# Filler transposes on the tensor engine at the end of the QKV phase and in the first step of the attention phase

A Trainium2 kernel in raw Bass, reviewed for correctness before it was run.

## The reference

~~~python
import numpy as np
import jax
import jax.numpy as jnp
def _softmax(x, axis=-1):
    return jax.nn.softmax(x, axis=axis)
def _gelu(x):
    return jax.nn.gelu(x, approximate=True)
def _silu(x):
    return jax.nn.silu(x)
def _sigmoid(x):
    return jax.nn.sigmoid(x)
def _layernorm(x, axis=-1, eps=1e-05):
    m = jnp.mean(x, axis=axis, keepdims=True)
    v = jnp.var(x, axis=axis, keepdims=True)
    return (x - m) / jnp.sqrt(v + eps)
def _scatter_add(tgt, idx, src, axis=0):
    return tgt.at[idx].add(src)
def _segment_sum(src, seg, n):
    return jax.ops.segment_sum(src, seg, n)
kernel_name = 'mk_cond_seq_d1_seqx_r2_b22e02'
def setup_inputs(seed: int=0):
    np.random.seed(seed)
    _w = jnp.asarray
    def _rec_inputs():
        import jax
        import jax.numpy as jnp
        _rk = jax.random.key(seed)
        x = 1.648e-05 + 1 * jax.random.normal(jax.random.fold_in(_rk, 1), (2, 2048, 576), jnp.float32)
        _lenS = 2048 - jax.random.randint(jax.random.fold_in(_rk, 7), (2,), 0, max(1, 2048 // 4) + 1, jnp.int32)
        _lenS2 = 2048 - jax.random.randint(jax.random.fold_in(_rk, 8), (2,), 0, max(1, 2048 // 4) + 1, jnp.int32)
        cond_1152 = 0.00914911 + 1.00357 * jax.random.normal(jax.random.fold_in(_rk, 11), (2, 576), jnp.float32)
        return (x, cond_1152)
    x, cond_1152 = _rec_inputs()
    def _L0_cond_setup():
        import jax, jax.numpy as jnp
        import numpy as np
        B, L, C = (8, 512, 576)
        H = 16
        D = C // H
        FF = int(C * 4.0)
        EPS = 1e-06
        def _layernorm(x):
            mu = jnp.mean(x, axis=-1, keepdims=True)
            var = jnp.mean(jnp.square(x - mu), axis=-1, keepdims=True)
            return (x - mu) * jax.lax.rsqrt(var + EPS)
        def _modulate(x, shift, scale):
            return x * (1.0 + scale) + shift
        def _attention(h, W_qkv, b_qkv, W_proj, b_proj):
            b, l, c = h.shape
            qkv = h @ W_qkv + b_qkv
            qkv = qkv.reshape(b, l, 3, H, D)
            q, k, v = (qkv[:, :, 0], qkv[:, :, 1], qkv[:, :, 2])
            scale = D ** (-0.5)
            scores = jnp.einsum('blhd,bmhd->bhlm', q * scale, k)
            attn = jax.nn.softmax(scores, axis=-1)
            o = jnp.einsum('bhlm,bmhd->blhd', attn, v).reshape(b, l, c)
            return o @ W_proj + b_proj
        key = jax.random.key(seed)
        ks = jax.random.split(key, 12)
        s = 0.02
        return {'x': jax.random.normal(ks[0], (B, L, C), jnp.float32), 'c': jax.random.normal(ks[1], (B, 1, C), jnp.float32), 'W_qkv': jax.random.normal(ks[2], (C, 3 * C), jnp.float32) * s, 'b_qkv': jnp.zeros((3 * C,), jnp.float32), 'W_proj': jax.random.normal(ks[3], (C, C), jnp.float32) * s, 'b_proj': jnp.zeros((C,), jnp.float32), 'W_fc1': jax.random.normal(ks[4], (C, FF), jnp.float32) * s, 'b_fc1': jnp.zeros((FF,), jnp.float32), 'W_fc2': jax.random.normal(ks[5], (FF, C), jnp.float32) * s, 'b_fc2': jnp.zeros((C,), jnp.float32), 'W_ada': jax.random.normal(ks[6], (C, 6 * C), jnp.float32) * s, 'b_ada': jnp.zeros((6 * C,), jnp.float32)}
    _L0_cond_all = _L0_cond_setup()
    _L0_cond_in = {k: v for k, v in _L0_cond_all.items() if k in ('W_qkv', 'b_qkv', 'W_proj', 'b_proj', 'W_fc1', 'b_fc1', 'W_fc2', 'b_fc2', 'W_ada', 'b_ada')}
    del _L0_cond_all
    return {'x': x, 'cond_1152': cond_1152, 'L0_cond_W_qkv': _L0_cond_in['W_qkv'], 'L0_cond_b_qkv': _L0_cond_in['b_qkv'], 'L0_cond_W_proj': _L0_cond_in['W_proj'], 'L0_cond_b_proj': _L0_cond_in['b_proj'], 'L0_cond_W_fc1': _L0_cond_in['W_fc1'], 'L0_cond_b_fc1': _L0_cond_in['b_fc1'], 'L0_cond_W_fc2': _L0_cond_in['W_fc2'], 'L0_cond_b_fc2': _L0_cond_in['b_fc2'], 'L0_cond_W_ada': _L0_cond_in['W_ada'], 'L0_cond_b_ada': _L0_cond_in['b_ada']}
def reference(x, cond_1152, L0_cond_W_qkv, L0_cond_b_qkv, L0_cond_W_proj, L0_cond_b_proj, L0_cond_W_fc1, L0_cond_b_fc1, L0_cond_W_fc2, L0_cond_b_fc2, L0_cond_W_ada, L0_cond_b_ada):
    import jax
    import jax.numpy as jnp
    def _L0_cond_ref(x, c, W_qkv, b_qkv, W_proj, b_proj, W_fc1, b_fc1, W_fc2, b_fc2, W_ada, b_ada):
        import jax, jax.numpy as jnp
        import numpy as np
        B, L, C = (8, 512, 576)
        H = 16
        D = C // H
        FF = int(C * 4.0)
        EPS = 1e-06
        def _layernorm(x):
            mu = jnp.mean(x, axis=-1, keepdims=True)
            var = jnp.mean(jnp.square(x - mu), axis=-1, keepdims=True)
            return (x - mu) * jax.lax.rsqrt(var + EPS)
        def _modulate(x, shift, scale):
            return x * (1.0 + scale) + shift
        def _attention(h, W_qkv, b_qkv, W_proj, b_proj):
            b, l, c = h.shape
            qkv = h @ W_qkv + b_qkv
            qkv = qkv.reshape(b, l, 3, H, D)
            q, k, v = (qkv[:, :, 0], qkv[:, :, 1], qkv[:, :, 2])
            scale = D ** (-0.5)
            scores = jnp.einsum('blhd,bmhd->bhlm', q * scale, k)
            attn = jax.nn.softmax(scores, axis=-1)
            o = jnp.einsum('bhlm,bmhd->blhd', attn, v).reshape(b, l, c)
            return o @ W_proj + b_proj
        ada = jax.nn.silu(c) @ W_ada + b_ada
        shift_msa, scale_msa, gate_msa, shift_mlp, scale_mlp, gate_mlp = jnp.split(ada, 6, axis=-1)
        h = _modulate(_layernorm(x), shift_msa, scale_msa)
        x = x + gate_msa * _attention(h, W_qkv, b_qkv, W_proj, b_proj)
        h = _modulate(_layernorm(x), shift_mlp, scale_mlp)
        mlp = jax.nn.gelu(h @ W_fc1 + b_fc1, approximate=True) @ W_fc2 + b_fc2
        x = x + gate_mlp * mlp
        return x
    x = _L0_cond_ref(x, cond_1152[:, None, :], L0_cond_W_qkv, L0_cond_b_qkv, L0_cond_W_proj, L0_cond_b_proj, L0_cond_W_fc1, L0_cond_b_fc1, L0_cond_W_fc2, L0_cond_b_fc2, L0_cond_W_ada, L0_cond_b_ada)
    return x
_drawn_inputs = setup_inputs
def setup_inputs(seed=0):
    import zlib
    import numpy as np
    out = dict(_drawn_inputs(seed))
    spreads = {'L0_cond_b_qkv': (0.0, 0.61),
     'L0_cond_b_proj': (0.0, 0.1),
     'L0_cond_b_fc1': (0.0, 0.426),
     'L0_cond_b_fc2': (0.0, 0.271),
     'L0_cond_b_ada': (0.0, 0.1)}
    factors = {}
    for name, (base, spread) in spreads.items():
        noise = np.random.default_rng([zlib.crc32(name.encode()), seed]).standard_normal(out[name].shape)
        drawn = base * np.exp(spread * noise) if base else spread * noise
        out[name] = jnp.asarray(drawn.astype(out[name].dtype))
    for name, factor in factors.items():
        out[name] = (out[name] * factor).astype(out[name].dtype)
    return out
~~~

## The kernel before

This version passed the check below.

Parts that the change does not touch are left out, as marked.

~~~python
from contextlib import ExitStack
import numpy as np
import concourse.bass as bass
from concourse import mybir
F = mybir.dt.float32
R = mybir.dt.float32r
ALU = mybir.AluOpType
ACT = mybir.ActivationFunctionType
AX = mybir.AxisListType
B = 2
L = 2048
C = 576
H = 16
D = 36
FF = 2304
T = B * L
EPS = 1e-6
SCALE = float(D) ** -0.5
CH = 512
NCH = T // CH
HCH = NCH // 2
KT = 5
NF = 2 * C // 128
HALF = C // 2
VW = D + 1
NH = B * H
LK = L // 2
ROWS = 46
UQ = 8
# ... lines 30 to 43 left out
class Scope:
    def __init__(self, nc, ctx, tag, top, side="left"):
        self.nc, self.ctx, self.tag, self.top, self.side = nc, ctx, tag, top, side
    def sb(self, name, shape, dt=F):
        return self.ctx.enter_context(self.nc.sbuf_tensor(f"{self.tag}_{name}", shape, dt, side=self.side))
    def ps(self, name, shape):
        return self.ctx.enter_context(self.nc.psum_tensor(f"{self.tag}_{name}", shape, F))
    def sem(self, name):
        return self.top.enter_context(self.nc.semaphore(f"{self.tag}_s_{name}"))
# ... lines 53 to 199 left out
class Ahead:
    def __init__(self, S, hh, hl, b1, new, kf):
# ... lines 202 to 206 left out
        G = FF // 6
# ... lines 208 to 252 left out
def program(nc, x, cond, W_qkv, b_qkv, W_proj, b_proj, W_fc1, b_fc1, W_fc2, b_fc2, W_ada, b_ada, out):
    xf = x.rearrange("b l c -> (b l) c")
    of = out.rearrange("b l c -> (b l) c")
    def dram(name, shape):
        return nc.dram_tensor(name, shape, F, kind="Internal").ap()
# ... lines 258 to 270 left out
    with ExitStack() as top:
        P = Scope(nc, top, "g", top)
        ident = P.sb("ident", [128, 128])
        adaT = P.sb("adaT", [128, 6, KT, 2])
        eps = P.sb("eps", [128, 1])
        bq = P.sb("bq", [128, NF])
        sc = P.sb("sc", [128, KT, 2])
        with ExitStack() as late:
            with ExitStack() as both:
                Q = Scope(nc, both, "q", top)
# ... lines 281 to 289 left out
                with ExitStack() as ctx:
                    tile = phase_qkv(nc, Scope(nc, ctx, "a", top), ident, adaT, eps, bq, sc, qs0, ks0, qb0, hh0, lo0,
                                     mx, gd, xf, cond, W_ada, b_ada, W_qkv, b_qkv, qkh, qkl, vd)
                E = Scope(nc, late, "e", top, "right")
# ... lines 294 to 296 left out
                with ExitStack() as ctx:
                    U = Scope(nc, ctx, "w", top)
                    stg, gt, w1 = [U.sb(f"stg{i}", [128, C]) for i in range(2)], U.sb("gt", [128, 2, C]), GatedWeights(U, 1)
                Z = Scope(nc, both, "z", top)
# ... lines 301 to 303 left out
                with ExitStack() as last:
                    W = Prefetch(Scope(nc, last, "w", top), stg, gt, [w0, w1], ah0, al0)
                    with ExitStack() as ctx:
                        rest = phase_attention(nc, Scope(nc, ctx, "b", top), W, tile, ident, qs0, ks0, qb0, k1, mx,
                                               gd, md, W_proj, b_proj, xf, qkh, qkl, vd, ot, sm, rm)
                    N = Ahead(Scope(nc, late, "n", top, "right"), [hh0, ah0], [lo0, al0],
                              mx[:, :, :].rearrange("p q k -> p (q k)")[:, 0:FF // 128], new, kf)
                    with ExitStack() as ctx:
                        phase_proj(nc, Scope(nc, ctx, "c", top), W, rest, first, N, ident, ks0, adaT, eps, xf, ot, sm, rm,
                                   W_fc1, b_fc1, hth, htl, hw, y1)
                with ExitStack() as ctx:
                    phase_mlp(nc, Scope(nc, ctx, "d", top), first, N, gd, hth, htl, hw, y1, y2, of, W_fc1, b_fc1, W_fc2,
                              b_fc2)
def phase_qkv(nc, A, ident, adaT, eps, bq, sc, qs0, ks0, qb0, hh0, lo0, mx, gd, xf, cond, W_ada,
              b_ada, W_qkv, b_qkv, qkh, qkl, vd):
    VS = (2, 3, 4, 5)
    UN = NF + 8
# ... lines 321 to 356 left out
    s_x, s_wq, s_wv = A.sems("x", 2), A.sems("wq", KT), A.sems("wv", KT)
    s_cond, s_ident, s_cz = A.sem("cond"), A.sem("ident"), A.sem("cz")
    s_ct, s_sc, s_am0, s_row0 = A.sem("ct"), A.sem("sc"), A.sem("am0"), A.sem("row0")
    s_vhi, s_vlo, s_qhi, s_qlo = A.sem("vhi"), A.sem("vlo"), A.sem("qhi"), A.sem("qlo")
# ... lines 361 to 373 left out
    V, QK = slice(2 * C, 3 * C), slice(0, 2 * C)
# ... lines 375 to 526 left out
    def tensor(e):
        def prepare(c, n):
# ... lines 529 to 535 left out
            for t in range(4):
                ins = e.transpose(pt[i % 2][:, t * 128:t * 128 + 128], xn[:, t, kt * 128:kt * 128 + 128], ident[:, :])
            ins.then_inc(s_tp, 1)
        def modulation(vi, p):
# ... lines 540 to 547 left out
                    n = 128 if kt < 4 else 64
                    for j in range(2):
                        ins = e.matmul(sp[j][64 * j:64 * j + 2, 0:HALF], sc[0:n, kt, :],
                                       wa[0:n, kt, j * HALF:(j + 1) * HALF], start=kt == 0, stop=kt == KT - 1)
                ins.then_inc(s_am, 1)
            elif p == 9 and v in (3, 4):
                e.wait_ge(s_row, 3 * vi + 3)
                for kt in range(KT):
                    ins = e.transpose(sp[0][:, kt * 2:kt * 2 + 2], row[:, kt * 128:kt * 128 + 128], ident[0:2, 0:2])
                ins.then_inc(s_tr, 1)
        def score_max(n):
            qb, k = n // 2, n % 2
            if n == 0:
                e.wait_ge(s_row, 12)
                e.wait_ge(s_q0, 128)
                e.wait_ge(s_hf, KT * NCH)
            queries, keys = slice(qb * 128, qb * 128 + 128), slice(k * 512, k * 512 + 512)
            for a in range(2):
                r = slice(64 * a, 64 * a + D)
                if n > 1:
                    e.wait_ge(s_mx, 2 * n - 3 + a)
                e.matmul((pt if n % 2 else sp)[a][:, :], qs0[r, queries], ks0[r, keys], start=True, stop=True).then_inc(s_s, 1)
        def max_rows():
            e.wait_ge(s_nm, 1)
            e.wait_ge(s_mx, 4 * UQ)
            e.transpose(sp[0][0:4, 0:128], nm[:, :], ident[:, :]).then_inc(s_mt, 1)
        def product(c, u, pairs, out):
            n = c * UN + u
            if n:
                e.wait_ge(s_lo, KT * (c + 1))
            if n >= 4:
                evacuated(e, n - 4)
            for k, (w, a) in enumerate(pairs):
                if n == 8 and k % 3 == 0:
                    e.wait_ge(s_qhi, k // 3 + 1)
                    e.wait_ge(s_qlo, k // 3 + 1)
                ins = e.matmul(out, w, a, start=k == 0, stop=k == 13)
            ins.then_inc(s_mm, 1)
        def first_products():
            pairs = [passes_t(wh, wl, wm, wr, hh[0], lo[0], slice(2 * C + u % 2 * HALF, 2 * C + (u % 2 + 1) * HALF),
                              slice(u // 2 * 128, u // 2 * 128 + 128)) for u in range(4)]
            for kt in range(KT):
                if kt == 0:
                    idle(8)
                e.wait_ge(s_hh, kt + 1)
                e.wait_ge(s_vhi, kt + 1)
                e.wait_ge(s_vlo, kt + 1)
                if kt == 4:
                    e.wait_ge(s_lo, KT)
                for u in range(4):
                    for k in (3 * kt, 3 * kt + 1):
                        w, a = pairs[u][k]
                        ins = e.matmul(pm[u][:, 0:HALF], w, a, start=k == 0, stop=k == 13)
                    if kt == KT - 1:
                        ins.then_inc(s_mm, 1)
                if kt < 3:
                    prepare(0, 7 + kt)
                if kt < 4:
                    e.wait_ge(s_lo, kt + 1)
                    for u in range(4):
                        w, a = pairs[u][3 * kt + 2]
                        e.matmul(pm[u][:, 0:HALF], w, a, start=False, stop=False)
        def idle(n):
            for _ in range(n):
                e.transpose(sp[1][:, 0:128], ident[:, :], ident[:, :])
        def first_modulation():
            for kt in range(KT):
                if kt == 1:
                    idle(12)
                n = 128 if kt < 4 else 65
                e.wait_ge(s_wq[kt], 16 if kt < 4 else 32)
                for j in (0, 2, 1, 3):
                    r = 64 * (j // 2)
                    ins = e.matmul(pm[j][r:r + 2, 0:HALF], sc[0:n, kt, :], wa0[kt][0:n, j * HALF:(j + 1) * HALF],
                                   start=kt == 0, stop=kt == KT - 1)
            ins.then_inc(s_am0, 1)
        def turn_modulation():
            e.wait_ge(s_row0, 7)
            for kt in range(KT):
                ins = e.transpose(sp[0][:, kt * 66:kt * 66 + 66], row0[:, kt * 128:kt * 128 + 128], ident[0:66, 0:66])
            ins.then_inc(s_am0, 1)
        e.wait_ge(s_ident, 2)
        idle(8)
        e.wait_ge(s_cond, 16)
        for kt in range(KT):
            ins = e.transpose(cT[:, kt, :], row[:, kt * 128:kt * 128 + 128], ident[0:2, 0:2])
        ins.then_inc(s_ct, 1)
        idle(8)
        e.wait_ge(s_sc, 5)
        first_modulation()
        e.wait_ge(s_ident, 3)
        for n in range(7):
            prepare(0, n)
        turn_modulation()
        for c in range(NCH):
            h, l = hh[c % 2], lo[c % 2]
            for k, (kind, n) in enumerate(steps(c)):
                if kind == "qk":
                    vi, p = mod_step(c, n)
                    if vi is not None:
                        modulation(vi, p)
                for m in maxima(c, kind, n):
                    score_max(m)
                if (c, kind, n) == (NCH - 1, "qk", 5):
                    max_rows()
                if (c, kind, n) == (0, "v", 0):
                    first_products()
                elif (c, kind, n) == (0, "v", 1):
                    pass
                elif kind == "qk":
                    product(c, 8 + n, passes(wh, wl, wm, wr, h, l, slice(n * 128, n * 128 + 128), slice(0, CH)),
                            pm[(c * UN + 8 + n) % 4][:, :])
                else:
                    for n2 in range(2):
                        u = 2 * n + n2
                        product(c, u, passes_t(wh, wl, wm, wr, h, l, slice(2 * C + n2 * HALF, 2 * C + (n2 + 1) * HALF),
                                               slice(n * 128, n * 128 + 128)), pm[(c * UN + u) % 4][:, 0:HALF])
                if c + 1 < NCH:
                    for p in step(c, k):
                        prepare(c + 1, p)
    def vector(e):
        def prepare(c, n):
            i = c % 2
            if n < 2:
                e.wait_ge(s_x[i], 16 * (c // 2 + 1))
                if c:
                    e.wait_ge(s_tp, KT * c)
                for t in range(2 * n, 2 * n + 2):
                    for g in range(2):
                        e.bn_stats(st[:, t, g, :], xin[i][:, t, g * HALF:(g + 1) * HALF]).then_inc(s_bn, 1)
            if n == 1:
                for t in range(4):
                    e.wait_ge(s_bn, 8 * c + 2 * t + 2)
                    e.bn_aggr(mv[:, t, :], st[:, t, :, :]).then_inc(s_st, 1)
                e.wait_ge(s_sd, c + 1)
                e.reciprocal(rs[:, :], sd[:, :]).then_inc(s_rs, 1)
            elif n in (2, 3):
                e.wait_ge(s_rs, c + 1)
                for t in range(2 * n - 4, 2 * n - 2):
                    for a, z, d in ((0, C, 0), (512, C, C)):
                        ins = e.tensor_scalar(xn[:, t, d:d + z - a], xin[i][:, t, a:z], mv[:, t, 0:1], rs[:, t:t + 1],
                                              ALU.subtract, ALU.mult)
                if n == 3:
                    ins.then_inc(s_xn, 1)
            elif 5 <= n < 10:
                kt = n - 5
                k = c * KT + kt
                j = k % 2
                e.wait_ge(s_hf, k + 1)
                if c > 1:
                    e.wait_ge(s_mm, UN * (c - 1))
                if k > 2:
                    e.tensor_copy(hh[i][:, kt, :], hf[j][:, :]).then_inc(s_hh, 1)
                e.wait_ge(s_hh, k + 1)
                if kt < 4:
                    e.tensor_tensor(lo[i][:, kt, :], hf[j][:, :], hh[i][:, kt, :].bitcast(F), ALU.subtract).then_inc(
                        s_lo, 1)
                else:
                    e.tensor_tensor(hh[i][64:128, kt, :], hf[j][64:128, :], hh[i][64:128, kt, :].bitcast(F),
                                    ALU.subtract).then_inc(s_lo, 1)
        def modulation(vi, p):
            v = VS[vi]
            if p == 3:
                e.wait_ge(s_am, vi + 1)
                e.wait_ge(s_bad, 32 * (vi + 1))
                if vi == 1:
                    e.wait_ge(s_gd, 16)
                elif vi > 1:
                    e.wait_ge(s_tr, vi - 1)
                for j in range(2):
                    e.tensor_tensor(row[:, j * HALF:(j + 1) * HALF], sp[j][64 * j:64 * j + 2, 0:HALF],
                                    bad[:, j * HALF:(j + 1) * HALF], ALU.add).then_inc(s_row, 1)
                e.wait_ge(s_row, 3 * vi + 2)
                e.tensor_copy(row[:, C:640], row[:, 512:C]).then_inc(s_row, 1)
            elif p == 9 and v in (3, 4):
                e.wait_ge(s_tr, vi)
                e.tensor_scalar(adaT[:, v, :, :].rearrange("p k b -> p (k b)"), sp[0][:, 0:10],
                                1.0 if v == 4 else 0.0, None, ALU.add).then_inc(s_ad, 1)
        def first_modulation():
            e.wait_ge(s_am0, 1)
            e.wait_ge(s_row0, 1)
            for j in range(2):
                e.tensor_copy(row0[0:2, j * HALF:(j + 1) * HALF], pm[j][0:2, 0:HALF]).then_inc(s_row0, 1)
            e.tensor_copy(row0[0:2, C:640], pm[1][0:2, HALF - 64:HALF]).then_inc(s_row0, 1)
            e.wait_ge(s_am0, 2)
            turned = sp[0][:, 0:66 * KT].rearrange("p (k r) -> p k r", r=66)
            for v in range(2):
                e.tensor_scalar(adaT[:, v, :, :], turned[:, :, 64 * v:64 * v + 2], 1.0 if v else 0.0, None,
                                ALU.add).then_inc(s_row0, 1)
        e.memset(row[:, C:640], 0.0).then_inc(s_cz, 1)
        e.memset(eps[:, :], EPS).then_inc(s_cz, 1)
        e.memset(row0[:, :], 0.0).then_inc(s_row0, 1)
        e.wait_ge(s_sc, 1)
        e.tensor_scalar(e1[:, :, :], ex[:, :, :], 1.0, None, ALU.add).then_inc(s_sc, 1)
        e.wait_ge(s_sc, 2)
        e.reciprocal(rc[:, :, :], e1[:, :, :]).then_inc(s_sc, 1)
        e.wait_ge(s_sc, 3)
        e.wait_ge(s_ct, 1)
        e.tensor_tensor(sc[:, :, :], cT[:, :, :], rc[:, :, :], ALU.mult).then_inc(s_sc, 1)
        e.wait_ge(s_sc, 4)
        e.memset(sc[64:65, 4, :], 1.0).then_inc(s_sc, 1)
        for n in range(5):
            prepare(0, n)
        first_modulation()
        for kt in range(KT):
            low(e, kt, V, sv, s_vhi, s_vlo)
            prepare(0, 5 + kt)
        for c in range(NCH):
            for k, (kind, n) in enumerate(steps(c)):
                if kind == "qk":
                    vi, p = mod_step(c, n)
                    if vi is not None:
                        modulation(vi, p)
                for m in maxima(c, kind, n):
                    for a in range(2):
                        e.wait_ge(s_s, 2 * m + a + 1)
                        k4 = m % 2 * 2 + a
                        e.tensor_reduce(mx[:, m // 2, k4:k4 + 1], (pt if m % 2 else sp)[a][:, :], AX.X, ALU.max).then_inc(
                            s_mx, 1)
                if (c, kind, n) == (NCH - 1, "qk", 4):
                    e.wait_ge(s_mx, 4 * UQ)
                    e.tensor_reduce(nm[:, :], mx[:, 0:4, :], AX.X, ALU.max, negate=True).then_inc(s_nm, 1)
                elif (c, kind, n) == (NCH - 1, "qk", 6):
                    e.wait_ge(s_mt, 1)
                    e.tensor_copy(mh[:, :], sp[0][0:4, 0:128]).then_inc(s_mh, 1)
                    e.wait_ge(s_mh, 1)
                    e.tensor_tensor(ml[:, :], sp[0][0:4, 0:128], mh[:, :].bitcast(F), ALU.subtract).then_inc(s_mh, 1)
                if kind == "qk" and not last(c, kind, n):
                    ft, j = c * NF + n, n % 2
                    e.wait_ge(s_tf, ft + 1)
                    e.tensor_tensor(tl[j][:, :], tf[j][:, :], th[j][:, :].bitcast(F), ALU.subtract).then_inc(s_tl, 1)
                elif kind == "v":
                    for n2 in range(2):
                        u = 2 * n + n2
                        e.wait_ge(s_mm, c * UN + u + 1)
                        if n2 == 0:
                            if c == 0 and n == 0:
                                e.wait_ge(s_bv, 32)
                            if n == 0 and c > 1:
                                e.wait_ge(s_vo[c % 2], 16 * (c // 2))
                        e.tensor_tensor(vx[c % 2][:, n2 * H // 2:(n2 + 1) * H // 2, n, 0:D],
# ... lines 789 to 850 left out
    def gpsimd(e):
        def ones(i):
            e.memset(vx[i][:, :, :, D:D + 1].rearrange("p h t o -> p (h t) o"), 1.0).then_inc(s_on, 1)
        e.memset(ident[:, :], 0.0).then_inc(s_ident, 1)
        e.wait_ge(s_ident, 1)
        e.affine_select(out=ident[:, :], in_=ident[:, :], compare_op=ALU.not_equal, fill=1.0, base=0,
                        pattern=[[-1, 128]], channel_multiplier=1).then_inc(s_ident, 1)
        e.wait_ge(s_ident, 2)
# ... lines 859 to 874 left out
def phase_attention(nc, A, W, tile, ident, qs0, ks0, qb0, k1, mx, gd, md, W_proj, b_proj, xf, qkh, qkl, vd,
                    ot, sm, rm):
    NB = 2
    NP = 8
    G = NH * 32
    NHB = G // 2
    NBLK = G // 8
    W0 = 24
    LAST = NHB // 2 - 8
    THERE = 2 * UQ
# ... lines 885 to 893 left out
    oc = W.oc
    ring = [A.ps(f"st{i}", [128, 512]) for i in range(3)]
    op = A.ps("op", [128, 512])
    ring += [A.ps(f"st{i}", [128, 512]) for i in range(3, 7)]
    (s_qa, s_qb), s_m, s_v, s_o = A.sems("qk", 2), A.sems("m", NB), A.sems("v", 2), W.s_o
    s_one = A.sem("one")
# ... lines 900 to 908 left out
    todo = THERE
    for hb in range(NHB + 1):
        s = Step()
        s.hb, s.last = hb, None
        s.b = hb // 2 if hb % 2 == 0 else None
        s.late = plan[-1].last if plan else 1
        s.units, s.scores = [], []
        for kind in ("mx", "st", "st", "mx"):
            if kind == "st" and hb < NHB:
                x = 4 * hb + 2 * len(s.scores)
                s.scores.append((x, use("st", x), use("st", x + 1)))
            elif kind == "mx" and todo < 32 * NH:
# ... lines 921 to 925 left out
        s.ready = s.b - LAST - 1 if s.b is not None and LAST < s.b <= LAST + KT else None
        s.now = hb - 1 if hb else None
        s.block = (hb - 5) // 4 if hb > 4 and hb % 4 == 1 else None
        s.sums = (hb - 7) // 4 if hb > 6 and hb % 4 == 3 else None
        s.summed = (hb - 11) // 4 if hb > 10 and hb % 4 == 3 else None
        s.inverse = (hb - 12) // 4 if hb > 11 and hb % 4 == 0 else None
        s.inverted = (hb - 14) // 4 if hb > 13 and hb % 4 == 2 else None
        s.divide = (hb - 16) // 4 if hb > 15 and hb % 4 == 0 else None
        s.over = (hb - 17) // 4 if hb > 16 and hb % 4 == 1 else None
        plan.append(s)
    def bank(k):
        return ring[k % 7]
    def bank_free(e, k):
        if k > 6:
# ... lines 940 to 952 left out
            e.wait_ge(s_m[h % NB], 64 * (4 * (h // NB) + u + (h % NB)))
    def weight(b):
        j, r = divmod(b - W0, 4) if b is not None else (-1, 0)
        return divmod(j, KT) if 0 <= j < 2 * KT and r == 0 else (None, None)
    def before(s, n):
        return None if s.b is None else s.b - n
    def sync(e):
        def load(h, rows, q, k, sem):
            i, b, hd = h % NB, h // H, h % H
            if h == 1:
                e.wait_ge(s_one, 1)
            else:
                e.wait_ge(s_st, 64 * (h - 1))
            if h == H:
                tile.stored(e)
            loaded(e, h - 1, sem)
            for dst, r, src, f0, n, t, w in rows(q[i], k[i], qkh, qkl, hd * D, C + hd * D, b * L):
                e.dma_start(dst[r:r + n, :].bitcast(F), src[f0:f0 + n, t:t + w]).then_inc(sem, 16)
        def load_v(h):
            if h > 1:
                e.wait_ge(s_pv, 32 * (h - 1))
            e.dma_start(vs[h % 2][:, :, :].rearrange("p k d -> p (k d)"), vd[h, :, :]).then_inc(s_v[h % 2], 16)
        def max_rows(p):
            h, u = divmod(p, 4)
            for j, m in enumerate((mh, ml)):
                e.wait_ge(s_mh, 2 * p - 1 + j)
                e.dma_start(md[j, :, :], m[:, :].bitcast(F)).then_inc(s_md, 16)
            e.wait_ge(s_md, 32 * p)
            for j in range(2):
                for r in (ROWS - 2 + j, 64 + ROWS - 2 + j):
                    e.dma_start(qb[h % NB][r:r + 1, u * 512:u * 512 + 512].bitcast(F),
                                md[j, :, :].rearrange("(b c) t -> c b t", b=4)[0:4, :, :]).then_inc(s_m[h % NB], 16)
        load_v(0)
        for b in range(2):
            e.dma_start(W.gt[:, b, :], gd[0, b, :].partition_broadcast(128)).then_inc(W.s_bc, 16)
            e.dma_start(W.gb[:, b, :], b_proj.partition_broadcast(128)).then_inc(W.s_bc, 16)
        tile.store(e, qkh, qkl)
        for s in plan:
            i, kt = weight(s.b)
            if i is not None:
                if i == 1 and kt < 2:
                    e.wait_ge(W.w[0].lo, KT)
                W.w[i].load(e, kt, W.stg, W_proj)
            if s.late is not None:
                max_rows(s.late)
            if s.inverse is not None:
                W.inverse_out(e, s.inverse, rm)
            if s.hb < NHB:
                h, r = divmod(s.hb, 16)
                if r == 0 and h + 1 < NH:
                    load(h + 1, rows_a, qa, ka, s_qa)
                if r == 8 and h + 1 < NH:
                    load(h + 1, rows_b, qb, kb, s_qb)
                if r == 4 and h + 1 < NH:
                    load_v(h + 1)
            if s.over is not None:
                W.store(e, s.over, ot)
            if s.block is not None:
                W.sums_out(e, s.block, sm)
            if s.sums is not None:
                W.sums_in(e, s.sums, sm)
            if s.inverted is not None:
                W.inverse_in(e, s.inverted, rm)
            if s.b == LAST - 2:
                for i in range(2):
                    e.wait_ge(s_o[i], 16 * NBLK // 4)
                W.load_tokens(e, 0, W.oi, ot)
            elif s.b == LAST + 1:
                W.load_x(e, 0, W.x1, xf)
        e.wait_ge(s_qa, 128 * (NH - 1))
        e.wait_ge(s_qb, 128 * (NH - 1))
        for i in range(NB):
            e.wait_ge(s_m[i], 64 * (4 * NH // NB - 1 + i))
        for i in range(2):
            e.wait_ge(s_v[i], 16 * NH // 2)
        e.wait_ge(W.s_a[0], 48)
        e.wait_ge(W.s_x[0], 16)
        e.wait_ge(W.s_bc, 64)
        e.wait_ge(W.s_sr, 16 * (NBLK - 1))
        e.wait_ge(W.s_rb, 16 * (NBLK - 3))
        for w in W.w:
            w.loaded(e)
    def tensor(e):
        def score_max(n, *slots):
            h, k = divmod(n, 32)
            q, c, i = k // 2, k % 2, h % NB
            queries, keys = slice(q * 128, q * 128 + 128), slice(c * 512, c * 512 + 512)
            if k == 0:
                loaded(e, h, s_qa)
            for a in range(2):
                r = slice(64 * a, 64 * a + D)
                bank_free(e, slots[a])
                e.matmul(bank(slots[a])[:, :], qa[i][r, queries], ka[i][r, keys], start=True, stop=True).then_inc(s_s, 1)
        def scores_t(x, *slots):
            h, p, j = x // 64, x // 16, x % 16 // 2
            i = h % NB
            if j == 0:
                loaded(e, h, s_qb)
                rows_there(e, p)
            keys, queries = slice(j * 128, j * 128 + 128), slice(p % 4 * 512, p % 4 * 512 + 512)
            for a in range(2):
                r = slice(64 * a, 64 * a + 64)
                bank_free(e, slots[a])
                e.matmul(bank(slots[a])[:, :], ka[i][r, keys], qa[i][r, queries], start=True, stop=False)
            for a in range(2):
                r = slice(64 * a, 64 * a + ROWS)
                e.matmul(bank(slots[a])[:, :], kb[i][r, keys], qb[i][r, queries], start=False, stop=True).then_inc(s_st, 1)
        def products(g):
            h, blk, j = g // 32, g // 8, g % 8
            if g % 32 == 0:
                e.wait_ge(s_v[h % 2], 16 * (h // 2 + 1))
            if g == 0:
                e.wait_ge(tile.s_tf, NCH * NF)
            elif j == 0:
                e.wait_ge(s_oa, 2 * blk)
            e.wait_ge(s_p, 2 * g + 2)
            for a in range(2):
                ins = e.matmul(op[64 * a:64 * a + VW, :], vs[h % 2][:, j + 8 * a, :],
                               pt[g % NP][:, a * 512:a * 512 + 512], start=j == 0, stop=j == 7)
            ins.then_inc(s_pv, 1)
        for s in plan:
            for u in s.units[0:1]:
                score_max(*u)
            for x in s.scores:
                scores_t(*x)
            for u in s.units[1:2]:
                score_max(*u)
            if s.now is not None:
                products(2 * s.now)
                products(2 * s.now + 1)
    def vector(e):
        def score_max(n, *slots):
            p, k = n // UQ, n % 32
            if p > 4:
                e.wait_ge(s_nm, p - 3)
            m, c = 2 * (n - THERE), k % 2
            for a in (0, 1) if c else (1, 0):
                src = bank(slots[a])[:, :]
                if c or a:
                    e.wait_ge(s_s, m + a + 1)
                else:
                    e.wait_ge(s_cp, m // 4 + 1)
                    src = early[:, :]
                col = 2 * c + a
                e.tensor_reduce(mx[:, k // 2, col:col + 1], src, AX.X, ALU.max).then_inc(s_mx, 1)
        def row_max(p):
            e.wait_ge(s_nm, p)
            if p > 1:
                e.wait_ge(s_mx, 2 * (UQ * (p + 1) - THERE))
                e.wait_ge(s_mt, p - 1)
            q = p % 4 * 4
            e.tensor_reduce(nm[:, 0:4], mx[:, q:q + 4, :], AX.X, ALU.max, negate=True).then_inc(s_nm, 1)
            e.wait_ge(s_nm, p + 1)
            if p > 1:
                e.wait_ge(s_mh, 2 * p - 2)
            e.transpose(nt[:, :], nm[:, :]).then_inc(s_mt, 1)
            e.wait_ge(s_mt, p)
            rows_there(e, p - 1)
            e.tensor_copy(mh[:, :], nt[:, :]).then_inc(s_mh, 1)
            e.wait_ge(s_mh, 2 * p - 1)
            e.tensor_tensor(ml[:, :], nt[:, :], mh[:, :].bitcast(F), ALU.subtract).then_inc(s_mh, 1)
        e.memset(nm[:, :], 0.0).then_inc(s_nm, 1)
        row_max(1)
        for s in plan:
            if s.block is not None:
                i = s.block % 2
                e.wait_ge(s_pv, 8 * (s.block + 1))
                if s.block > 1:
                    e.wait_ge(s_oc, s.block - 1)
                e.tensor_copy(oa[i][:, :], op[64:64 + VW, :]).then_inc(s_oa, 1)
                e.tensor_copy(ob[i][:, :], op[0:VW, :]).then_inc(s_oa, 1)
            if s.hb == 0:
                tile.low(e)
            for u in s.units:
                score_max(*u)
                if u[0] % UQ == UQ - 1:
                    row_max(u[0] // UQ)
            if s.summed is not None:
                W.invert(e, s.summed)
    def scalar(e):
        def first_out(n, slot, _):
            m = 2 * (n - THERE)
            e.wait_ge(s_s, m + 1)
            if m:
                e.wait_ge(s_mx, m - 2)
            e.activation(early[:, :], bank(slot)[:, :], ACT.Copy).then_inc(s_cp, 1)
        def exps(x, k):
            g, a = divmod(x, 2)
            e.wait_ge(s_st, x + 1)
            if g >= NP and a == 0:
                e.wait_ge(s_pv, g - NP + 1)
            e.activation(pt[g % NP][:, a * 512:a * 512 + 512], bank(k)[:, :], ACT.Exp, scale=SCALE).then_inc(s_p, 1)
        for s in plan:
            if s.hb == 0:
                tile.evict(e)
            for u in s.units[0:1]:
                first_out(*u)
            for x, *slots in s.scores:
                for a in range(2):
                    exps(x + a, slots[a])
            i, kt = weight(before(s, 2))
            if i is not None:
                W.w[i].high(e, kt, W.stg)
            kt = plan[s.hb - 1].ready if s.hb else None
            if kt is not None:
                e.wait_ge(W.s_a[0], 48)
                e.activation(W.ah[:, kt, :], W.oi[:, kt, :], ACT.Copy).then_inc(W.s_ah, 1)
    def gpsimd(e):
        def low(kt):
            e.wait_ge(W.s_ah, kt + 1)
            if kt == 0:
                e.wait_ge(s_st, 64 * (NH - 1))
            if kt < 4:
                e.tensor_tensor(W.al[:, kt, :], W.oi[:, kt, :], W.ah[:, kt, :].bitcast(F), ALU.subtract).then_inc(
                    W.s_al, 1)
            else:
                e.wait_ge(W.s_al, kt)
                e.wait_ge(W.s_xg, 4)
                e.tensor_tensor(W.ah[64:128, kt, :], W.oi[64:128, kt, :], W.ah[64:128, kt, :].bitcast(F),
                                ALU.subtract).then_inc(W.s_al, 1)
                e.wait_ge(W.s_al, KT)
        def bias(t):
            e.wait_ge(W.s_x[0], 16)
            e.tensor_tensor(W.x1[:, t, :], W.x1[:, t, :], W.gb[:, 0, :], ALU.add).then_inc(W.s_xg, 1)
        e.memset(kb[1].bitcast(F), 1.0).then_inc(s_one, 1)
        e.wait_ge(s_one, 1)
        for w in W.w:
            w.zero(e)
        e.wait_ge(W.s_bc, 64)
        for b in range(2):
            e.tensor_tensor(W.gb[:, b, :], W.gb[:, b, :], W.gt[:, b, :], ALU.mult).then_inc(W.s_gb, 1)
        e.wait_ge(W.s_gb, 2)
        for s in plan:
            if s.divide is not None:
                W.divide(e, s.divide)
            if s.block is not None:
                i = s.block % 2
                e.wait_ge(s_oa, 2 * s.block + 2)
                if s.block > 3:
                    e.wait_ge(s_o[i], 16 * (s.block // 2 - 1))
                e.tensor_tensor(oc[s.block % 4][:, :], oa[i][:, :], ob[i][:, :], ALU.add).then_inc(s_oc, 1)
            i, kt = weight(before(s, 1))
            if i is not None:
                W.w[i].gate(e, kt, W.stg, W.gt)
            i, kt = weight(before(s, 2))
            if i is not None:
# ... lines 1199 to 1211 left out
def phase_proj(nc, A, W, rest, first, N, ident, ks0, adaT, eps, xf, ot, sm, rm, W_fc1, b_fc1, hth, htl, hw,
# ... lines 1213 to 1215 left out
    NR = 9
# ... lines 1217 to 1233 left out
    SPARE = NCH - 1
# ... lines 1235 to 1291 left out
    def split(c):
        return KT if c else 0
    def ring(c, n):
        return (KT * (c - 1) + n) % NR
    def ring_free(e, c, n):
# ... lines 1297 to 1303 left out
    def sync(e):
# ... lines 1305 to 1317 left out
        for kind, c, n in work():
# ... lines 1319 to 1360 left out
            elif kind == "store":
# ... lines 1362 to 1367 left out
                elif c < SPARE:
                    for kt in (range(3), range(3, KT))[n]:
                        r = 128 if kt < 4 else 64
                        e.wait_ge(s_hf, c * KT + kt + 1)
                        e.dma_start(hw[kt, 0:r, rows], hr[0:r, ring(c, kt), :]).then_inc(s_ho[c % 2], 16)
        first.loaded(e)
        for i in range(2):
# ... lines 1375 to 1380 left out
    def tensor(e):
        for kind, c, n in work():
            i, k = c % 2, c * KT + n
            if kind == "back":
                e.wait_ge(s_xn, 4 * (c + 1))
                turned_free(e, kind, k)
                for t in range(4):
                    ins = e.transpose(pt[place[kind, k] % 4][:, t * 128:t * 128 + 128],
                                      xn[:, t, n * 128:n * 128 + 128], ident[:, :])
                ins.then_inc(s_tb, 1)
            elif kind == "fc1":
# ... lines 1392 to 1479 left out
    def scalar(e):
# ... lines 1481 to 1487 left out
        for kind, c, n in work():
# ... lines 1489 to 1513 left out
            elif kind == "back" and c not in (0, SPARE):
                e.wait_ge(s_tb, k + 1)
                ring_free(e, c, n)
                e.activation(hr[:, ring(c, n), :], pt[place[kind, k] % 4][:, :], ACT.Identity,
                             bias=adaT[:, 3, n, b:b + 1], scale=adaT[:, 4, n, b:b + 1]).then_inc(s_hf, 1)
            elif kind == "back":
# ... lines 1520 to 1571 left out
def phase_mlp(nc, A, first, N, gd, hth, htl, hw, y1, y2, of, W_fc1, b_fc1, W_fc2, b_fc2):
    NT = FF // 2 // 128
    FH = FF // 2
    G3 = FH // 3
    NN = 2 * NCH
# ... lines 1577 to 1596 left out
    ORDER = [0, NCH - 1] + list(range(1, NCH - 1))
    s_af, s_ah, s_al, s_f2, s_ug, s_y = (A.sem("af"), A.sem("ah"), A.sem("al"), A.sem("f2"),
                                               A.sem("ug"), A.sem("y"))
    DONE = 5
# ... lines 1601 to 1626 left out
    def bank(n, f):
        ring = pf + pm if n == 0 else pf[0:1] + pm + pf[1:4]
        return ring[f % 8]
    GROUP = 6
    def old_read(e, k):
# ... lines 1632 to 1635 left out
    WHOLE = [n for n in range(2, NN) if ORDER[n % NCH] not in (0, NCH - 1)]
# ... lines 1637 to 1882 left out
_INS = ["x", "cond_1152", "L0_cond_W_qkv", "L0_cond_b_qkv", "L0_cond_W_proj", "L0_cond_b_proj", "L0_cond_W_fc1",
        "L0_cond_b_fc1", "L0_cond_W_fc2", "L0_cond_b_fc2", "L0_cond_W_ada", "L0_cond_b_ada"]
def kernel(**inputs):
# ... lines 1886 to 1889 left out
    for name in _INS:
        a = np.ascontiguousarray(inputs[name])
        arrays[f"in_{name}"] = a
        args.append(nc.dram_tensor(f"in_{name}", a.shape, mybir.dt.from_np(a.dtype), kind="ExternalInput").ap())
    args.append(nc.dram_tensor("out_0", (B, L, C), F, kind="ExternalOutput").ap())
# ... lines 1895 to 1898 left out
~~~

## The change

The tensor engine's clock drops after a stretch of idleness, and the hand-over from the QKV phase to the attention phase leaves such a stretch. The change fills it with dummy transposes of the identity. Ten go to `sp[1]` after the last QKV product, and six go to `ring[6]` in step 0 of attention, between the transposed scores and the second maximum unit. The results are never read, and no semaphore or wait is added.

~~~diff
--- before.py
+++ after.py
@@ -664,8 +664,9 @@
                                                slice(n * 128, n * 128 + 128)), pm[(c * UN + u) % 4][:, 0:HALF])
                 if c + 1 < NCH:
                     for p in step(c, k):
                         prepare(c + 1, p)
+        idle(10)
     def vector(e):
         def prepare(c, n):
             i = c % 2
             if n < 2:
@@ -1069,13 +1070,18 @@
             for a in range(2):
                 ins = e.matmul(op[64 * a:64 * a + VW, :], vs[h % 2][:, j + 8 * a, :],
                                pt[g % NP][:, a * 512:a * 512 + 512], start=j == 0, stop=j == 7)
             ins.then_inc(s_pv, 1)
+        def idle(n):
+            for _ in range(n):
+                e.transpose(ring[6][:, 0:128], ident[:, :], ident[:, :])
         for s in plan:
             for u in s.units[0:1]:
                 score_max(*u)
             for x in s.scores:
                 scores_t(*x)
+            if s.hb == 0:
+                idle(6)
             for u in s.units[1:2]:
                 score_max(*u)
             if s.now is not None:
                 products(2 * s.now)
~~~

## The check

The check is the build for the chip, then a run in the instruction-level simulator with its race detector on. The run must end, and the outputs must be finite and agree with the reference within bounds. The ways it can end:

A. it passes
B. a data race: two accesses to the same memory (SBUF, PSUM or DRAM) that nothing orders, a PSUM bank conflict among them
C. a semaphore race: a wait that different increments can meet, or an increment or clear that is not ordered with a wait and can change what the wait sees
D. deadlock or hang: instructions wait on each other for ever, whether the build finds the cycle, the simulator stops, or the run times out
E. NaN or inf turns up in an output or on the way
F. wrong values: finite, but they differ from the reference by more than the check allows
G. a read of memory that was never written or still holds another tile's data, or an access out of bounds
H. the build refuses the kernel: no space, an operand or instruction that the hardware rules do not allow, or a check of the builder such as low-precision accumulation
I. the chip stops the program with an error

## The review, before the run

**`sp[1]` at the end of phase_qkv (most exposed).** `idle(10)` overwrites `sp[1][:, 0:128]` with no wait of its own, so earlier waits must cover every reader of that bank.
- The modulation sums read `sp[j]` and raise `s_row`. `score_max(0)` waits `s_row >= 12`, which is 3 increments for each of 4 modulations, so all are done.
- Score units 0 to 15 alternate banks, and even ones use `sp`. The last write to `sp[1]` is unit 14, reduced by vector.
- `score_max(15)` only proves `s_mx >= 28`, which covers units up to 13. That alone would leave unit 14's read open.
- `max_rows()` closes it. At chunk 7, "qk" step 5, the tensor engine runs `e.wait_ge(s_mx, 4 * UQ)`, that is 32 = 16 units × 2. This is every reduction, and it precedes `idle(10)` in program order.
- After that, vector reads only `sp[0][0:4, 0:128]` for `mh` and `ml`. Score outputs are 512 fp32 wide, so `sp[0]` and `sp[1]` are separate 2 KiB banks. A concurrent read of `sp[0]` does not collide.

**Deferred last tile.** Chunk 7, n = 8 is product 7·17+16 = 135, in `pm[3]`. Its eviction runs in the next phase through `tile.evict`. The filler does not touch `pm`. `products(0)` waits on `tile.s_tf` before writing `op`, which fits `op` being that bank.

**`ring[6]` in attention.** The ring holds st0 to st6, so index 6 exists and is not `op`. In step 0 the order "mx", "st", "st", "mx" takes two slots each: 0,1; 2,3; 4,5; 6,7.
- When `idle(6)` runs, slots 0 to 5 are issued and none of them maps to `ring[6]`. No reader in this phase can hold it.
- The next writer is unit 17 in slot 6, on the same engine, with `start=True` over all 512 columns. PSUM writes from the tensor engine land in issue order.
- Vector reads that bank only after `s_s`, which the real matmul raises. The filler cannot leak into `mx`.
- Against leftovers of the previous phase, the old code already wrote `ring[6]` at this point. `bank_free` starts with `if k > 6`, and unit 17 has k = 17, so `loaded` is not called. The filler relies on the same ordering as the matmul right behind it.

**Accumulation bits.** The Trainium skill's PSUM page says a starting write clears bits over the whole bank in the quadrants it touches. No group is open in `sp[1]` at the end of QKV. None is open in `ring[6]` in step 0. The score groups in slots 2 to 5 are closed by `stop=True` in their own banks. `op` accumulates elsewhere, from step 1.

**`ident`.** It lives in the outermost scope and is already a parameter of `phase_attention`. The tensor engine passed `e.wait_ge(s_ident, 2)` before first using it. `phase_proj` transposes with it later, so attention must leave it intact. Reads only; contents are 0 and 1, so no NaN.

**Semaphores and hangs.** Neither filler waits or increments. All counts (`s_s`, `s_st`, `s_pv`, `s_mm`, `s_mx`) are unchanged, so no wait changes meaning and no cycle can form.

**Legality.** fp32 [128,128] in, fp32 [128,128] out to PSUM, all starting at partition 0. This is the form the passing version already used in `idle(8)` and `idle(12)`. Both helpers are defined before use inside their `tensor(e)`.

**Numerics.** No value that is read depends on the filler.

**Least trust.** `idle(10)` on `sp[1]`, because its safety comes from a wait placed for another purpose in `max_rows`. Undisplayed code could in principle read that bank late, though no displayed use suggests it.

Chances: A 94%, B 3%, C 0.5%, D 0.5%, E 0.3%, F 0.5%, G 0.5%, H 0.5%, I 0.2%.

Forecast: A.

## The result

The version passed the check.

## An earlier try

An earlier version of this change failed with a data race:

~~~text
PsumBankConflict: PSUM bank conflict (core 0): Activation READ(a_pm3) and the earlier PE WRITE(b_op) both use PSUM bank 3, partitions 0-31, and nothing orders them: the earlier instruction is PE instruction #2236 and engine Activation is only synchronized with PE instructions through #2223. Two engines may not access one 2048-byte PSUM bank within the same 32-partition quadrant at the same time, reads included and whether or not their bytes overlap (here partitions 0-127 on PE and 0-127 on Activation): the bank is one single-ported RAM per partition and the hardware does not arbitrate. On trn2 the NEFF runs to completion and NRT reports TRAINIUM_NC_ERROR_TYPE_PSUM_COLLISION (NRT_EXEC_COMPLETED_WITH_ERR, code 1004), a colliding read can return corrupted data and a colliding Activation or DVE write is mostly dropped; measured for every pairing of a PE write, an Activation read or write and a DVE read or write in one block, clean across quadrants and across banks. Order the two with a semaphore wait, or put them on different banks. (neuron-cc's scheduler fences such pairs, in a pass concourse does not run; Tile serializes the accesses to each PSUM bank.)
[cut]
~~~

From that version to this one:

~~~diff
--- before.py
+++ after.py
@@ -1067,30 +1067,28 @@
             elif j == 0:
                 e.wait_ge(s_oa, 2 * blk)
             e.wait_ge(s_p, 2 * g + 2)
             for a in range(2):
                 ins = e.matmul(op[64 * a:64 * a + VW, :], vs[h % 2][:, j + 8 * a, :],
                                pt[g % NP][:, a * 512:a * 512 + 512], start=j == 0, stop=j == 7)
             ins.then_inc(s_pv, 1)
         def idle(n):
             for _ in range(n):
-                e.transpose(op[:, 0:128], ident[:, :], ident[:, :])
+                e.transpose(ring[6][:, 0:128], ident[:, :], ident[:, :])
         for s in plan:
             for u in s.units[0:1]:
                 score_max(*u)
             for x in s.scores:
                 scores_t(*x)
             if s.hb == 0:
-                idle(3)
+                idle(6)
             for u in s.units[1:2]:
                 score_max(*u)
-            if s.hb == 0:
-                idle(4)
             if s.now is not None:
                 products(2 * s.now)
                 products(2 * s.now + 1)
     def vector(e):
         def score_max(n, *slots):
             p, k = n // UQ, n % 32
             if p > 4:
                 e.wait_ge(s_nm, p - 3)
             m, c = 2 * (n - THERE), k % 2
~~~

## Which parts matter

Each of these was run through the same check:

- the change without its part at lines 668 to 668 (from `def vector(e):`) of the kernel before: passed the check
- the change without its part at lines 1078 to 1078 (from `for u in s.units[1:2]:`) of the kernel before: passed the check

## Why

Both fillers write PSUM without a wait or an increment. What matters is whether earlier waits on the tensor engine already cover every other engine's use of the target banks.

**The earlier try decides which bank is wrong.** It wrote `e.transpose(op[:, 0:128], ident[:, :], ident[:, :])` in step 0. The tool named "Activation READ(a_pm3) and the earlier PE WRITE(b_op)", both in PSUM bank 3. The last QKV product is 7·17 + 8 + 8 = 135, and 135 % 4 = 3, so it lies in `pm[3]`.

Its eviction is deferred: the scalar engine runs `tile.evict(e)` at `s.hb == 0` of attention. The legitimate first write of `op` comes in `products(0)` at step 1, behind `e.wait_ge(tile.s_tf, NCH * NF)`, a wait for 72. The filler in step 0 ran before that wait.

**`ring[6]` in this version.** The `ring` list has seven entries and leaves `op` out. With slots handed out in sequence, step 0 uses 0,1 for unit 16, then 2,3 and 4,5 for the scores, then 6,7 for unit 17. The function `use` is left out, so this numbering is inferred.

`bank_free` begins `if k > 6:`, so slot 6 shows no wait. Unit 17 has `k` = 17, so `loaded` is skipped too. The version before therefore wrote `ring[6]` at this same place behind the same waits, and passed.

The filler adds earlier writes by the same engine to that bank. The next matmul is `start=True` over 512 columns, and the reader waits on `s_s`, which only the real matmul raises.

**`sp[1]` at the end of QKV.** Even score units write `sp` and vector reduces them. The wait inside `score_max(15)` reaches 2·15 − 3 + 1 = 28, which covers units 0 to 13 and leaves unit 14 open. `max_rows` then runs `e.wait_ge(s_mx, 4 * UQ)`, a wait for 32, before `idle(10)`.

The modulation reads of `sp[j]` are covered by `e.wait_ge(s_row, 12)`. The later vector reads, `sp[0][0:4, 0:128]` into `mh` and `ml`, are in the other tensor. Choosing `sp[0]` for this filler could have met those reads, since no displayed wait stands between; that is not run.

**Values.** Nothing reads a filler's output. No accumulation group is open in either target bank when the filler runs, so clearing that bank's written-bits loses nothing.

**The runs with a part left out.** The change without its part at line 668, the call `idle(10)`, passed, and so did the change without its part at line 1078, the call `idle(6)`. Neither filler relies on the other being present.

**Not settled.** The step from the failing version also removed a second call, `idle(4)`, and changed `idle(3)` to `idle(6)`. The bank alone was not varied in a run, although both old calls wrote `op`. The tool text is cut after the first report. The QKV allocation lines are left out, so which QKV tensor shares the bank of `ring[6]` is not shown. No timing is shown, so whether either filler helps is open.

## On a chip

The pass shows ordering and values in the simulator, not speed. The Trainium skill's page "TensorE: Matmul & The Clock Gate" says transpose mode does not count as busy for the clock gate in the way matmuls do, so whether these transposes keep the clock up needs a chip run. No chip run is shown.

## The review in hindsight

The review was right, and two steps decided it. For `sp[1]` it saw that `score_max(15)` proves only `s_mx >= 28`, and it went on to the 32 in `max_rows`, earlier in the same engine's program. For `ring[6]` it argued that the matmul behind the filler already wrote that bank from the same place with no wait between, so the filler needs no ordering that the passing version lacked.

It also worked out that the last QKV tile is product 135 in `pm[3]`, evicted late, and that the wait on `tile.s_tf` in `products(0)` "fits `op` being that bank". The earlier try's report confirms this: `a_pm3` and `b_op` are both in bank 3. It rightly put the least trust in the filler whose cover is a wait placed for another purpose.

## What to carry to other kernels

A write that nobody reads still occupies its PSUM bank, and an access by another engine to that bank in the same 32-partition quadrant, with nothing ordering the two, conflicts with it even through a differently named tensor of the previous phase. When filler work is added near a phase boundary, list the reads and writes the old phase deferred and the waits that guard each bank's first legitimate write, and check that the filler stands behind them. A candidate to look at first is a bank that the same engine already writes at that place with no wait between; check there too that the filler touches no other quadrants than that write, that no accumulation group is open in the bank, and that no reader still needs its contents.
